# A change to a kernel

A Trainium2 kernel in raw Bass. Each change is traced through the code before it is run; then its result is given, and at the end why.

## The inputs

From the reference program:

~~~python
kernel_name = 'mk_flamingo_gated_d1_seqx_r8_4ef6cb'
~~~

The reference program's inputs, by name, type and shape:

~~~text
x: float32 [32, 128, 128]
ctx_1024: float32 [32, 120, 128]
mask_Bx1x1xS2_ik0: int32 [32, 1, 1, 120]
g_xattn: float32 [1]
g_ffn: float32 [1]
L0_xattn_Wq: float32 [128, 128]
L0_xattn_bq: float32 [128]
L0_xattn_Wk: float32 [128, 128]
L0_xattn_bk: float32 [128]
L0_xattn_Wv: float32 [128, 128]
L0_xattn_bv: float32 [128]
L0_ffn_w_up: float32 [512, 128]
L0_ffn_w_down: float32 [128, 512]
~~~

## The kernel

This version passes the check below. Parts that the changes do not touch are left out, as marked.

~~~python
from contextlib import ExitStack
import concourse.bass as bass
from concourse import mybir
F32 = mybir.dt.float32
F32R = mybir.dt.float32r
BF16 = mybir.dt.bfloat16
I32 = mybir.dt.int32
ALU = mybir.AluOpType
ACT = mybir.ActivationFunctionType
AX = mybir.AxisListType
B, S, D = 32, 128, 128
KV = 120
H, HD = 16, 8
F = 512
NB = 4
QUADS = B // NB
R = 4
PAIRS = 2
J = 4
FC = F // 128
LN_EPS = 1e-5
RMS_EPS = 1e-8
SCALE = float(HD) ** -0.5
VC = 32
MASKED_SCORE = -1e30
MASKED_EXP = -1e38
def flamingo_kernel(nc, x, context, mask, g_xattn, g_ffn, wq, bq, wk, bk, wv, bv, w_up, w_down, out):
    ctx = ExitStack()
    with ctx:
        def sb(name, shape, dt=F32):
            return ctx.enter_context(nc.sbuf_tensor(name, shape, dt))
        def psum(name, shape):
            return ctx.enter_context(nc.psum_tensor(name, shape, F32))
        def sem(name):
            return ctx.enter_context(nc.semaphore(name))
# ... lines 36 to 51 left out
        exp_bias_quad = [sb(f"exp_bias_quad{p}", [KV, NB]) for p in range(2)]
        mask_all = sb("mask_all", [QUADS, NB * KV], I32)
        masked = sb("masked", [QUADS, NB * KV])
        masked_rows = sb("masked_rows", [2, QUADS, NB * KV])
        minus_half = sb("minus_half", [128, B + 1])
        half = sb("half", [128, B + 1])
# ... lines 58 to 113 left out
        ps_o = psum("ps_o", [128, 512])
        ps_p = psum("ps_p", [128, 512])
        k_bank = [ps_k[:, r * 512:(r + 1) * 512] for r in range(R)]
        abs_total = ps_o[:, 3 * S:3 * S + 2]
        turned_max = ps_o[:, 2 * S:3 * S]
        ld_x = [sem(f"ld_x{p}") for p in range(2)]
        ld_x_late = [sem(f"ld_x_late{p}") for p in range(2)]
        ld_w = [sem(f"ld_w{n}") for n in range(3)]
        ld_masks = sem("ld_masks")
# ... lines 123 to 134 left out
        vzero_ok = sem("vzero_ok")
        vones_ok = sem("vones_ok")
        pad_ok = [sem(f"pad_ok{p}") for p in range(2)]
        tanh_ok = sem("tanh_ok")
# ... lines 139 to 155 left out
        xt_ps = sem("xt_ps")
        xt_ok = sem("xt_ok")
        ct_ps = sem("ct_ps")
        ct_ok = sem("ct_ok")
        q_ps = sem("q_ps")
        q_ok = sem("q_ok")
        k_ps = sem("k_ps")
        k_ok = sem("k_ok")
        v_ps = sem("v_ps")
        v_ok = sem("v_ok")
# ... lines 166 to 182 left out
        x2_ok = sem("x2_ok")
        stats2_ok = sem("stats2_ok")
        moments2_ok = sem("moments2_ok")
        gap_ok = sem("gap_ok")
        root_ok = sem("root_ok")
        den2_ok = sem("den2_ok")
        scale2_ok = sem("scale2_ok")
        abs_ok = sem("abs_ok")
        abs_ps = sem("abs_ps")
        thresh_ok = sem("thresh_ok")
        neg_ok = sem("neg_ok")
        tern_ok = sem("tern_ok")
        ternt_ps = sem("ternt_ps")
        ternt_ok = sem("ternt_ok")
        y_ok = sem("y_ok")
        yt_ps = sem("yt_ps")
        yhi_ok = sem("yhi_ok")
        ylo_ok = sem("ylo_ok")
        up_ps = sem("up_ps")
        gelu_ok = sem("gelu_ok")
        sq_ok = sem("sq_ok")
        sqsum_ok = sem("sqsum_ok")
        down_ps = sem("down_ps")
        ssq_ps = sem("ssq_ps")
        meansq_ok = sem("meansq_ok")
        rms_ok = sem("rms_ok")
        rmse_ok = sem("rmse_ok")
        pairs_ok = sem("pairs_ok")
        rinv_ok = sem("rinv_ok")
        res_ok = sem("res_ok")
        st_out = sem("st_out")
        EXP0, O0, X20 = 1, 1, 1
        GELU0, SUM0, MEANSQ0, RES0 = FC, 1, 1, NB
        XT, CT, QP, KP, VP = "x", "context", "Q", "K", "V"
        before_products = {0: XT, 1: QP, 2: KP}
        after_products = {0: CT, 3: VP}
        early_query = (1, 2)
        first_tasks = ((CT, 0, ps_p[:]), (KP, 0, k_bank[1]), (XT, 0, k_bank[0]), (QP, 0, k_bank[3]),
                       (VP, 0, k_bank[2]), (CT, 1, k_bank[0]), (XT, 1, k_bank[1]), (KP, 1, ps_p[:]))
        by_vector = ((CT, 1), (XT, 1))
        spare_pair = ps_k[:, 2 * 512:4 * 512]
        def by_dimension(ap):
            return ap.rearrange("p (r n i) -> p r i n", r=R, n=R)
        SEGMENTS = (slice(0, B + 1 - 2 * NB), slice(B + 1 - 2 * NB, B + 1 - NB), slice(B + 1 - NB, B + 1))
        block = ctx.enter_context(nc.Block())
        def quads(eng, step):
            with eng.Fori(0, QUADS // 2 - 1) as it:
                for par in range(2):
                    step(it, par, 2)
            step(QUADS // 2 - 1, 0, 1)
            step(QUADS // 2 - 1, 1, 0)
        def quads_deep(eng, step):
            with eng.Fori(0, QUADS // 2 - 2) as it:
                for par in range(2):
                    step(it, par, 4)
            for last in range(4):
                step(QUADS // 2 - 2 + last // 2, last % 2, 3 - last)
        def spread_pairs(eng, par):
            for u in range(PAIRS):
                eng.dma_start(q_pairs[par][0::2, u, :].bitcast(F32), q_all[64 * u:64 * u + 64, :]) \
                    .then_inc(first_ok[par], 16)
        def spread_diag(eng, par, blocks=range(R)):
            for n in blocks:
                eng.dma_start(q_diag[par][n::R, n, :], q_all[n::R, :]).then_inc(diag_ok[par], 16)
        @block.sync
        def _(sp):
            def load_x(q, loaded):
                sp.dma_start(xs[:, bass.ds(q * NB + 1, NB), :], x[bass.ds(q * NB, NB)].rearrange("b s d -> s b d")) \
                    .then_inc(loaded, 16)
            def load_context(q, par):
                sp.dma_start(context_in[:, par], context[bass.ds(q * NB, NB)].rearrange("b k d -> k b d")) \
                    .then_inc(ld_ctx[par], 16)
# ... lines 255 to 265 left out
            def spread_keys(q, par, u):
                sp.wait_ge(k_ok, q + 1)
                for n in range(R):
                    sp.dma_start(k_pairs[par][2 * n::2 * R, u, n, :].bitcast(F32),
                                 k_all[par][64 * u + n:64 * u + 64:R, :]).then_inc((first_ok, rest_ok)[u][par], 16)
            def spread_mask(q, par):
                sp.dma_start(k_pairs[par][1::64].bitcast(F32).rearrange("p u n c -> p (u n) c"),
                             masked_rows[:, bass.ds(q, 1), :].to_broadcast([2, PAIRS * R, NB * KV])) \
                    .then_inc(first_ok[par], 16)
# ... lines 275 to 277 left out
            sp.dma_start(v_bias[:], bv.rearrange("(o n) -> o n", o=1).to_broadcast([128, D])).then_inc(ld_v_bias, 16)
            load_x(2, ld_x_late[0])
            sp.wait_ge(pad_ok[0], 3)
            spread_keys(0, 0, 0)
# ... lines 282 to 285 left out
            spread_diag(sp, 0, (3,))
            load_x(3, ld_x_late[1])
            sp.wait_ge(ct_ps, 1)
            load_context(2, 0)
# ... lines 290 to 299 left out
            sp.dma_start(wd_raw[:], w_down).then_inc(ld_ffn, 16)
            def step(k, par, ahead):
                q = 2 * k + par
                if ahead >= 4:
                    sp.wait_ge(xt_ps, q + 3)
                    load_x(q + 4, ld_x_late[par])
                if ahead >= 3:
                    sp.wait_ge(ct_ps, q + 2)
                    load_context(q + 3, 1 - par)
                if ahead >= 2:
                    sp.wait_ge(q_ok, q + 3)
                    spread_pairs(sp, par)
                    spread_keys(q + 2, par, 0)
                    spread_mask(q + 2, par)
                    spread_keys(q + 2, par, 1)
                    spread_diag(sp, par)
            quads_deep(sp, step)
            with sp.Fori(0, QUADS - 1) as q:
                sp.wait_ge(res_ok, RES0 + NB * (q + 1))
                sp.dma_start(out[bass.ds(q * NB, NB)].rearrange("b s d -> s b d"),
                             xs[:, bass.ds(q * NB + 1, NB), :]).then_inc(st_out, 16)
            for b in (B - NB, B - NB // 2):
                sp.wait_ge(res_ok, RES0 + b + NB // 2)
                sp.dma_start(out[b:b + NB // 2].rearrange("b s d -> s b d"), xs[:, b + 1:b + 1 + NB // 2, :]) \
                    .then_inc(st_out, 16)
            sp.wait_ge(st_out, 16 * (QUADS + 1))
        @block.gpsimd
        def _(pool):
# ... lines 328 to 335 left out
            def deviations(q):
                pool.wait_ge(vareps_ok, q + 1)
                pool.tensor_tensor(rstd[:], var_eps[:], minus_half[:, 0:NB], ALU.pow).then_inc(rstd_ok, 1)
            def add_bias(q):
                pool.wait_ge(xn_ok, NB * (q + 1))
                pool.tensor_tensor(xs[:, bass.ds(q * NB + 1, NB), :], xs[:, bass.ds(q * NB + 1, NB), :],
                                   gated_bias[:].rearrange("p (o n) -> p o n", o=1).to_broadcast([S, NB, D]),
                                   ALU.add).then_inc(xb_ok, 1)
            def exp_biases(q, par):
                pool.tensor_copy(exp_bias_quad[par][:], exp_bias[:, bass.ds(q * NB, NB)]).then_inc(bquad_ok, 1)
            def value_ones(par):
                pool.memset(bass.AP(v_blocks[par], 16, [[NB * H * VC, KV], [2 * VC, NB * H // 2], [VC + 1, 2]]), 1.0) \
                    .then_inc(vones_ok, 1)
            def pad_keys(n):
                cols = slice(n * PAIRS * R * NB * KV // 2, (n + 1) * PAIRS * R * NB * KV // 2)
                pool.memset(k_rows[1][:, cols].bitcast(F32), 0.0).then_inc(pad_ok[1], 1)
# ... lines 352 to 370 left out
            def roots(n):
                cols = SEGMENTS[n]
                pool.wait_ge(moments2_ok, 5 * n + 4)
                pool.tensor_tensor(root[:, cols], var2[:, cols], half[:, cols], ALU.pow).then_inc(root_ok, 1)
                pool.wait_ge(moments2_ok, 5 * n + 5)
                pool.tensor_tensor(root_eps[:, cols], var2_eps[:, cols], half[:, cols], ALU.pow) \
                    .then_inc(root_ok, 1)
            def step(k, par, ahead):
                q = 2 * k + par
                if ahead:
                    pool.wait_ge(exp_ok, PAIRS * NB * q + EXP0)
                    exp_biases(q + 1, 1 - par)
                if ahead < 2:
                    roots(1 - ahead)
                if ahead >= 3:
                    deviations(q + 3)
                    add_bias(q + 3)
            quads_deep(pool, step)
            roots(2)
            def stage(k, par, ahead):
                q = 2 * k + par
                pool.wait_ge(meansq_ok, MEANSQ0 + q + 1)
                pool.tensor_tensor(rms[:], mean_sq[:], half[:, 0:NB], ALU.pow).then_inc(rms_ok, 1)
                pool.wait_ge(rms_ok, q + 1)
                pool.tensor_tensor(rms_eps[:], rms[:], eps[:], ALU.add).then_inc(rmse_ok, 1)
            quads(pool, stage)
        @block.scalar
        def _(act):
# ... lines 399 to 405 left out
            def weights_out(n, done):
                act.wait_ge(wt_ps, done)
                act.activation(w_t[:, n, :].rearrange("p (r i n) -> p r i n", r=R, n=R),
                               by_dimension(k_bank[n][:, 0:D]), ACT.Copy).then_inc(wt_ok, 1)
            def evacuate(task, q, par, bank):
                if task == XT:
                    act.wait_ge(xt_ps, q + 1)
                    act.activation(xn_t[:], bank, ACT.Copy).then_inc(xt_ok, 1)
                elif task == CT:
                    act.wait_ge(ct_ps, q + 1)
                    act.activation(context_t[:].rearrange("p b k -> p (b k)"), bank[:, 0:NB * KV], ACT.Copy) \
                        .then_inc(ct_ok, 1)
                elif task == QP:
                    act.wait_ge(q_ps, q + 1)
                    act.activation(q_all[:], bank, ACT.Identity, bias=qk_bias[:, 0:1]).then_inc(q_ok, 1)
                elif task == KP:
                    act.wait_ge(k_ps, q + 1)
                    act.activation(k_all[par][:], bank[:, 0:NB * KV], ACT.Identity, bias=qk_bias[:, 1:2]) \
                        .then_inc(k_ok, 1)
                else:
                    act.wait_ge(vzero_ok, 1 + par)
                    act.wait_ge(v_ps, q + 1)
                    act.activation(bass.AP(v_blocks[par], 0, [[NB * H * VC, KV], [2 * VC, NB * H // 2],
                                                              [VC + HD, 2], [1, HD]]),
                                   bank[0:KV].rearrange("p (m a i) -> p m a i", a=2, i=HD), ACT.Copy) \
                        .then_inc(v_ok, 1)
            weights_out(1, 1)
            for task, q, bank in first_tasks:
                if (task, q) == (KP, 0):
                    act.wait_ge(bias_ps, 1)
                    act.activation(qk_bias[:], k_bank[3][:, 0:2], ACT.Copy).then_inc(bias_ok, 1)
                    weights_out(0, 2)
                    act.wait_ge(bias_ok, 1)
                if (task, q) not in by_vector:
                    evacuate(task, q, q, bank)
                if (task, q) == (XT, 0):
                    act.wait_ge(ld_gates, 32)
                    act.activation(tanh_g[:], gates[:], ACT.Tanh).then_inc(tanh_ok, 1)
                    act.wait_ge(wt_ps, 3)
                    act.wait_ge(tanh_ok, 1)
                    act.activation(w_t[:, 2, :], k_bank[2][:, 0:D], ACT.Copy, scale=tanh_g[:, 0:1]).then_inc(wt_ok, 1)
                if (task, q) == (QP, 0):
                    act.wait_ge(pad_ok[0], 3)
                    act.wait_ge(q_ok, 1)
                    spread_pairs(act, 0)
                    spread_diag(act, 0, (0, 1, 2))
            act.activation(ident_b[:], ident[:], ACT.Copy).then_inc(ident_b_ok, 1)
            act.wait_ge(diag_ok[0], 16 * R)
            act.wait_ge(first_ok[0], 16 * (R + 1 + PAIRS))
            evacuate(QP, 1, 1, ps_p[:])
            act.activation(gelu_warm[:], tanh_g[:, 0:1], ACT.Exp).then_inc(exp_ok, EXP0)
            def high_part(q, par):
                act.wait_ge(yt_ps, q + 1)
                act.activation(y_hi[par][:], ps_p[:], ACT.Copy).then_inc(yhi_ok, 1)
            def out_of_bank(t):
                act.wait_ge(o_ps, O0 + t)
                act.activation(att_t[:].rearrange("p a s -> p (a s)"), ps_o[:, 0:2 * S], ACT.Copy).then_inc(o_ok, 1)
            def maxima_to_rows():
                act.activation(max_rows[:], turned_max, ACT.Copy).then_inc(maxrows_ok, 1)
            act.wait_ge(maxt_ps, 1)
            maxima_to_rows()
            def step(k, par, ahead):
                q = 2 * k + par
                for b in range(NB):
                    t = NB * q + b
                    if b == 0:
                        act.wait_ge(bquad_ok, q + 1)
                    act.wait_ge(st_ps, t + 1)
                    late = (b - 1) % NB
                    more = ahead >= (2 if b else 1)
                    for u in range(PAIRS):
                        act.activation(probs[b % 2][:, 2 * u:2 * u + 2].rearrange("p r n s -> p (r n s)"),
                                       ps_k[0:KV, u * 1024:(u + 1) * 1024], ACT.Exp,
                                       bias=exp_bias_quad[par][:, b:b + 1], scale=SCALE).then_inc(exp_ok, 1)
                        if u == 0 and more and late == 0:
                            evacuate(XT, q + 2, par, ps_p[:])
                    if more and late == 1:
                        act.wait_ge(diag_ok[1 - par], 16 * R * (k + par + 1))
                        evacuate(QP, q + 2, par, ps_p[:])
                    if more and late == 2:
                        evacuate(KP, q + 2, par, ps_p[:])
                    if ahead == 0 and b == 0:
                        act.wait_ge(ternt_ps, 1)
                        act.activation(wu_t[:], ps_p[:], ACT.Copy).then_inc(ternt_ok, 1)
                    if ahead == 0 and b == 1:
                        act.wait_ge(ternt_ps, 2)
                        act.activation(wd_t[:].rearrange("p c d -> p (c d)"), ps_p[:], ACT.Copy, scale=tanh_g[:, 1:2]) \
                            .then_inc(ternt_ok, 1)
                    if ahead == 0 and b > 1:
                        high_part(b - 2, b - 2)
                    if ahead == 0 and b == 3:
                        act.activation(gelu_warm[:], tanh_g[:, 0:1], ACT.Gelu)
                    out_of_bank(t)
                    if ahead or b < 3:
                        maxima_to_rows()
                    if more and late == 0:
                        evacuate(CT, q + 2, par, ps_p[:])
                    if more and late == 3:
                        evacuate(VP, q + 1, 1 - par, ps_p[:])
            quads(act, step)
            out_of_bank(B)
            def gelus(q, par):
                for c in range(FC):
                    act.wait_ge(up_ps, FC * q + c + 1)
                    act.activation(act_h[par][:, c, :], k_bank[c], ACT.Gelu).then_inc(gelu_ok, 1)
            def square(q, par):
                act.wait_ge(sqsum_ok, SUM0 + q)
                for c in range(FC):
                    act.wait_ge(gelu_ok, GELU0 + FC * q + c + 1)
                    act.activation(squares[:, c, :], act_h[par][:, c, :], ACT.Square).then_inc(sq_ok, 1)
            gelus(0, 0)
            square(0, 0)
            def stage(k, par, ahead):
                q = 2 * k + par
                if ahead:
                    gelus(q + 1, 1 - par)
                if ahead == 2:
                    high_part(q + 2, par)
                if ahead:
                    square(q + 1, 1 - par)
            quads(act, stage)
        @block.tensor
        def _(pe):
            def warm_up(n, bank=ps_q):
                for _ in range(n):
                    pe.matmul(bank[:, 0:128], ident[:], ident[:], start=True, stop=True)
            pe.wait_ge(ident_ok, 1)
            warm_up(6)
            def turn_raw(n):
                pe.wait_ge(ld_w[n], 16)
                pe.transpose(k_bank[n][:, 0:D], w_raw[:, n, :], ident[:]).then_inc(wt_ps, 1)
            turn_raw(1)
            warm_up(5)
            turn_raw(0)
            turn_raw(2)
            def prepare(task, q, k, par, bank):
                if task == XT:
                    pe.wait_ge(xn_ok, NB * (q + 1))
                    for b in range(NB):
                        mm = pe.transpose(bank[:, b * S:(b + 1) * S], xn[:, b, :], ident[:])
                    mm.then_inc(xt_ps, 1)
                elif task == CT:
                    pe.wait_ge(ld_ctx[par], 16 * (k + 1))
                    for b in range(NB):
                        mm = pe.transpose(bank[:, b * KV:(b + 1) * KV], context_in[:, par, b, :], ident[0:KV, 0:KV])
                    mm.then_inc(ct_ps, 1)
                elif task == QP:
                    pe.wait_ge(xt_ok, q + 1)
                    pe.matmul(bank, w_t[:, 0, :], xn_t[:], start=True, stop=True).then_inc(q_ps, 1)
                elif task == KP:
                    pe.wait_ge(ct_ok, q + 1)
                    pe.matmul(bank[:, 0:NB * KV], w_t[:, 1, :], context_t[:].rearrange("p b k -> p (b k)"),
                              start=True, stop=True).then_inc(k_ps, 1)
                else:
                    pe.wait_ge(ct_ok, q + 1)
                    for b in range(NB):
                        mm = pe.matmul(bank[0:KV, b * D:(b + 1) * D], context_t[:, b, :], w_t[:, 2, :],
                                       start=True, stop=True)
                    mm.then_inc(v_ps, 1)
            def by_query(b, par, u, banks=ps_q[:]):
                for s in range(2):
                    rows = slice(64 * s, 64 * s + 64)
                    mm = pe.matmul(banks[:, s * 512:s * 512 + R * KV], q_pairs[par][rows, u, b * S:(b + 1) * S],
                                   k_pairs[par][rows, u, :, b * KV:(b + 1) * KV], start=True, stop=True)
                mm.then_inc(s_ps, 1)
            def by_key(b, par):
                for r in range(R):
                    rows = slice(32 * r, 32 * r + 32)
                    pe.matmul(k_bank[r][0:KV], k_all[par][rows, b * KV:(b + 1) * KV],
                              q_diag[par][rows, :, b * S:(b + 1) * S], start=True, stop=False)
            def turn_maxima(b):
                for r in range(R):
                    mm = pe.matmul(turned_max[32 * r:32 * r + 32], neg_max[b % 2][:, r, :], ident_b[:], start=True, stop=True)
                return mm
            def shift():
                for n in range(R):
                    for r in range(R):
                        rows = slice(32 * r, 32 * r + R)
                        mm = pe.matmul(k_bank[r][0:KV, n * S:(n + 1) * S], row_of[rows, n, :], max_rows[rows, :],
                                       start=False, stop=(n == R - 1))
                mm.then_inc(st_ps, 1)
            def products(b, par, u):
                for a in range(2):
                    for j in range(J):
                        h = 8 * u + 2 * j + a
                        mm = pe.matmul(ps_o[32 * j:32 * j + 32, u * S:(u + 1) * S], v_blocks[par][:, b, h, :],
                                       probs[b % 2][:, h // R, h % R, :], start=(a == 0), stop=(a == 1))
                return mm
            def turn_back(t):
                pe.wait_ge(o_ok, t + 1)
                for n in range(2):
                    mm = pe.transpose(ps_o[:, n * S:(n + 1) * S], att_t[:, n, :], ident[:])
                mm.then_inc(t_ps, 1)
            for task, q, bank in first_tasks:
                if (task, q) == (KP, 0):
                    pe.wait_ge(ld_qk_bias, 32)
                    pe.wait_ge(ident_d_ok, 1)
                    pe.matmul(k_bank[3][:, 0:2], ident_d[:], qk_bias_raw[:], start=True, stop=True).then_inc(bias_ps, 1)
                    pe.wait_ge(wt_ok, 1)
                elif (task, q) == (XT, 0):
                    pe.wait_ge(wt_ok, 2)
                elif (task, q) == (QP, 0):
                    pe.wait_ge(maskf_ok, 1)
                    pe.transpose(ps_o[0:KV, 0:B], mask_rows_f[:], ident[0:B, 0:B]).then_inc(maskt_ps, 1)
                    pe.wait_ge(bias_ok, 1)
                    warm_up(2)
                elif (task, q) == (VP, 0):
                    pe.wait_ge(wt_ok, 3)
                elif (task, q) == (XT, 1):
                    pe.wait_ge(k_ok, 1)
                    warm_up(2)
                prepare(task, q, 0, q, bank)
                if (task, q) == (CT, 0):
                    warm_up(3)
            warm_up(4)
            def first_of_quad(npar, times):
                pe.wait_ge(first_ok[npar], 16 * (R + 1 + PAIRS) * times)
            def rest_of_quad(npar, times):
                pe.wait_ge(rest_ok[npar], 16 * R * times)
            def diag_of_quad(npar, times):
                pe.wait_ge(diag_ok[npar], 16 * R * times)
            first_of_quad(0, 1)
            by_query(0, 0, 0)
            pe.wait_ge(k_ok, 2)
            prepare(QP, 1, 0, 1, ps_p[:])
            rest_of_quad(0, 1)
            pe.wait_ge(v_ok, 1)
            by_query(0, 0, 1, spare_pair)
            pe.wait_ge(max_ok, 1)
            by_query(1, 0, 0)
            pe.wait_ge(ident_b_ok, 1)
            pe.wait_ge(expb_ok, 1)
            pe.wait_ge(max_ok, 2)
            turn_maxima(0).then_inc(maxt_ps, 1)
            diag_of_quad(0, 1)
            by_key(0, 0)
            pe.wait_ge(rowof_ok, 1)
            pe.wait_ge(maxrows_ok, 1)
            shift()
            pe.wait_ge(max_ok, 3)
            by_query(1, 0, 1)
            pe.wait_ge(q_ok, 2)
            prepare(VP, 1, 0, 1, ps_p[:])
            pe.wait_ge(ones_ok, 1)
            for n in range(2):
                pe.matmul(ps_o[:, n * S:(n + 1) * S], ones[:], ones[:], start=True, stop=True)
            pe.wait_ge(max_ok, 4)
            turn_maxima(1).then_inc(o_ps, O0)
            by_query(2, 0, 0)
            pe.wait_ge(max_ok, 5)
            by_query(2, 0, 1)
            def turn_weights(n):
                pe.wait_ge(tern_ok, n + 1)
                for c in range(FC):
                    mm = pe.transpose(ps_p[:, c * 128:(c + 1) * 128], tern[:, n, c * 128:(c + 1) * 128], ident[:])
                mm.then_inc(ternt_ps, 1)
            def turn_y(q):
                pe.wait_ge(y_ok, NB * (q + 1))
                for b in range(NB):
                    mm = pe.transpose(ps_p[:, b * S:(b + 1) * S], y[:, b, :], ident[:])
                mm.then_inc(yt_ps, 1)
            def next_task(task, q, k, par):
                if task == XT:
                    pe.wait_ge(v_ok, q)
                elif task == CT:
                    pe.wait_ge(xt_ok, q + 1)
                elif task == QP:
                    pe.wait_ge(ct_ok, q + 1)
                elif task == KP:
                    pe.wait_ge(q_ok, q + 1)
                else:
                    pe.wait_ge(k_ok, q + 1)
                prepare(task, q, k, par, ps_p[:])
            def step(k, par, ahead):
                q = 2 * k + par
                for b in range(NB):
                    t = NB * q + b
                    pars = [(par + (b + n) // NB) % 2 for n in range(4)]
                    more = [ahead or b + n < NB for n in range(4)]
                    pe.wait_ge(exp_ok, EXP0 + PAIRS * (t + 1))
                    if more[1]:
                        if b == 3:
                            diag_of_quad(pars[1], k + par + 1)
                        by_key((b + 1) % NB, pars[1])
                        pe.wait_ge(maxrows_ok, t + 2)
                        shift()
                    if more[2]:
                        pe.wait_ge(max_ok, PAIRS * (t + 3))
                    if more[3] and b in early_query:
                        if b == 1:
                            first_of_quad(pars[3], k + par + 1)
                        by_query((b + 3) % NB, pars[3], 0)
                    if ahead == 1 and b == 0:
                        pe.wait_ge(o_ok, t + 1)
                        pe.wait_ge(abs_ok, 2)
                        pe.matmul(abs_total, ones[:], abs_sum[:], start=True, stop=True).then_inc(abs_ps, 1)
                    turn_back(t)
                    if b in before_products and ahead >= 2:
                        next_task(before_products[b], q + 2, k + 1, par)
                    if ahead == 1 and b == 3:
                        pe.wait_ge(v_ok, QUADS)
                        turn_weights(0)
                    if ahead == 0 and b == 0:
                        pe.wait_ge(ternt_ok, 1)
                        turn_weights(1)
                    if ahead == 0 and b == 1:
                        pe.wait_ge(ternt_ok, 2)
                        turn_y(0)
                    if ahead == 0 and b == 2:
                        pe.wait_ge(ylo_ok, 1)
                        turn_y(1)
                    if more[3] and b not in early_query:
                        if b == 1:
                            first_of_quad(pars[3], k + par + 1)
                        by_query((b + 3) % NB, pars[3], 0)
                    pe.wait_ge(att_ok, t + 1)
                    if b == 0:
                        pe.wait_ge(v_ok, q + 1)
                    for u in range(PAIRS):
                        mm = products(b, par, u)
                    if more[2]:
                        mm = turn_maxima(b + 2)
                    mm.then_inc(o_ps, 1)
                    if b in after_products and ahead >= 2:
                        next_task(after_products[b], q + 2, k + 1, par)
                    if more[3]:
                        if b == 1:
                            rest_of_quad(pars[3], k + par + 1)
                        pe.wait_ge(max_ok, PAIRS * (t + 3) + 1)
                        by_query((b + 3) % NB, pars[3], 1)
            quads(pe, step)
            def up(q, par):
                pe.wait_ge(yhi_ok, q + 1)
                pe.wait_ge(ylo_ok, q + 1)
                for c in range(FC):
                    w = wu_t[:, c * 128:(c + 1) * 128]
                    pe.wait_ge(gelu_ok, FC * q + c + 1)
                    pe.matmul(k_bank[c], w, y_hi[par][:], start=True, stop=False)
                    pe.matmul(k_bank[c], w, y_lo[par][:], start=False, stop=True).then_inc(up_ps, 1)
            def sum_squares(q, par):
                pe.wait_ge(sqsum_ok, SUM0 + q + 1)
                pe.wait_ge(meansq_ok, MEANSQ0 + q)
                for b in range(NB):
                    mm = pe.matmul(ps_o[:, b:b + 1], square_sum[:, par, b * S:(b + 1) * S], ones[:, 0:1],
                                   start=True, stop=True)
                mm.then_inc(ssq_ps, 1)
            def down(q, par, n):
                pe.wait_ge(gelu_ok, GELU0 + FC * (q + 1))
                pe.wait_ge(res_ok, RES0 + NB * (q - 1) + 2 * (n + 1))
                for b in (2 * n, 2 * n + 1):
                    for c in range(FC):
                        mm = pe.matmul(ps_q[:, n * 512 + (b % 2) * D:n * 512 + (b % 2 + 1) * D],
                                       act_h[par][:, c, b * S:(b + 1) * S], wd_t[:, c, :],
                                       start=(c == 0), stop=(c == FC - 1))
                mm.then_inc(down_ps, 1)
            up(0, 0)
            turn_back(B)
            pe.wait_ge(att_ok, B + 1)
            def stage(k, par, ahead):
                q = 2 * k + par
                if ahead:
                    up(q + 1, 1 - par)
                if ahead == 2:
                    turn_y(q + 2)
                down(q, par, 0)
                sum_squares(q, par)
                down(q, par, 1)
            quads(pe, stage)
        @block.vector
        def _(dve):
            def measure_x(q, loaded, times, batches):
                dve.wait_ge(loaded, 16 * times)
                for b in batches:
                    dve.bn_stats(stats[:, b, :], xs[:, q * NB + b + 1, :]).then_inc(stats_ok, 1)
            def moments_of_x(q):
                for b in range(NB):
                    dve.bn_aggr(moments[:, b, :], stats[:, b, :]).then_inc(moments_ok, 1)
                dve.wait_ge(moments_ok, NB * (q + 1))
                dve.tensor_scalar(var_eps[:], moments[:, :, 1], LN_EPS, None, ALU.add).then_inc(vareps_ok, 1)
            def normalise(q, batches):
                dve.wait_ge(rstd_ok, q + 1)
                dve.wait_ge(xt_ps, q)
                for b in batches:
                    dve.tensor_scalar(xn[:, b, :], xs[:, q * NB + b + 1, :], moments[:, b, 0:1],
                                      rstd[:, b:b + 1], ALU.subtract, ALU.mult).then_inc(xn_ok, 1)
            def maximum(t, b, u, banks=ps_q[:]):
                dve.wait_ge(s_ps, PAIRS * t + u + 1)
                dve.tensor_reduce(neg_max[b % 2][:, 2 * u:2 * u + 2, 0:R],
                                  banks.rearrange("p (r c) -> p r c", r=2)[:, :, 0:R * KV]
                                  .rearrange("p r (n k) -> p r n k", n=R),
                                  AX.X, ALU.max, negate=True).then_inc(max_ok, 1)
            turned = ps_o[:, 0:2 * S].rearrange("p (m c) -> p m c", c=VC)
            def finish(t):
                dve.wait_ge(t_ps, t + 1)
                dve.reciprocal(inv_den[:].rearrange("p (m a) -> p m a", a=2), turned[:, :, 2 * HD:2 * HD + 2]) \
                    .then_inc(den_ok, 1)
                dve.wait_ge(den_ok, t + 1)
                dve.tensor_tensor(att[:].rearrange("p (m a i) -> p m a i", a=2, i=HD),
                                  turned[:, :, 0:2 * HD].rearrange("p m (a i) -> p m a i", a=2),
                                  inv_den[:].rearrange("p (m a o) -> p m a o", a=2, o=1).to_broadcast([S, H // 2, 2, HD]),
                                  ALU.mult).then_inc(att_ok, 1)
            def residual(t):
                dve.wait_ge(att_ok, t + 1)
                dve.tensor_tensor(xs[:, t, :], xs[:, t, :], att[:], ALU.add).then_inc(x2_ok, 1)
            def measure(t):
                dve.wait_ge(x2_ok, X20 + t + 1)
                dve.bn_stats(stats2[:, t], xs[:, t, :]).then_inc(stats2_ok, 1)
# ... lines 813 to 817 left out
            dve.wait_ge(ld_x[0], 16)
            measure_x(0, ld_x[0], 1, range(NB))
            dve.wait_ge(stats_ok, NB)
            moments_of_x(0)
            dve.wait_ge(ld_mask_all, 16)
            dve.tensor_scalar(masked[:], mask_all[:], 0.0, MASKED_SCORE, ALU.is_equal, ALU.mult).then_inc(masked_ok, 1)
# ... lines 824 to 826 left out
            for b in range(NB):
                dve.tensor_scalar(xn[:, b, :], xs[:, b + 1, :], moments[:, b, 0:1],
                                  rstd[:, b:b + 1], ALU.subtract, ALU.mult).then_inc(xn_ok, 1)
            measure_x(1, ld_x[1], 1, range(NB))
            dve.wait_ge(stats_ok, 2 * NB)
            moments_of_x(1)
            dve.tensor_reduce(row_sum[:], ident[:].rearrange("p (r c) -> p c r", r=R)[:, 0:R], AX.X, ALU.add) \
                .then_inc(rowsum_ok, 1)
            dve.memset(mean_gap[:], 0.0).then_inc(gelu_ok, GELU0)
            dve.memset(xs[:, 0, :], 0.0).then_inc(x2_ok, X20)
            dve.wait_ge(maskt_ps, 1)
            dve.tensor_scalar(exp_bias[:], ps_o[0:KV, 0:B], 0.0, MASKED_EXP, ALU.is_equal, ALU.mult).then_inc(expb_ok, 1)
            normalise(1, range(NB))
            dve.wait_ge(v_ps, 1)
            dve.wait_ge(ct_ps, 2)
            dve.tensor_copy(context_t[:].rearrange("p b k -> p (b k)"), k_bank[0][:, 0:NB * KV]).then_inc(ct_ok, 1)
            dve.wait_ge(q_ps, 1)
            dve.wait_ge(xt_ps, 2)
            dve.tensor_copy(xn_t[:], k_bank[1]).then_inc(xt_ok, 1)
            measure_x(2, ld_x_late[0], 1, range(NB))
            dve.wait_ge(stats_ok, 3 * NB)
            moments_of_x(2)
            dve.wait_ge(rowsum_ok, 1)
            dve.tensor_copy(row_of[:], row_sum[:].rearrange("p (n o) -> p n o", o=1).to_broadcast([128, R, KV])) \
                .then_inc(rowof_ok, 1)
            dve.wait_ge(maxzero_ok, 2)
            maximum(0, 0, 0)
            dve.wait_ge(tanh_ok, 1)
            dve.wait_ge(ld_v_bias, 16)
            dve.tensor_scalar(gated_bias[:], v_bias[:], tanh_g[:, 0:1], None, ALU.mult).then_inc(gbias_ok, 1)
            maximum(0, 0, 1, spare_pair)
            maximum(1, 1, 0)
            normalise(2, (0, 1))
            maximum(1, 1, 1)
            normalise(2, (2, 3))
            maximum(2, 2, 0)
            maximum(2, 2, 1)
            dve.wait_ge(x2_ok, X20)
            raws = [wu_raw[:].rearrange("p c d -> p (c d)"), wd_raw[:]]
            def weight_sum(n):
                dve.wait_ge(ld_ffn, 32)
                dve.tensor_reduce(abs_sum[:, n:n + 1], raws[n], AX.X, ALU.add, apply_absolute_value=True) \
                    .then_inc(abs_ok, 1)
            def thresholds():
                dve.wait_ge(abs_ps, 1)
                dve.tensor_scalar(thresh[:], abs_total, 1.0 / (F * D), 0.5, ALU.mult, ALU.mult).then_inc(thresh_ok, 1)
                dve.tensor_scalar(neg_thresh[:], abs_total, 1.0 / (F * D), -0.5, ALU.mult, ALU.mult) \
                    .then_inc(thresh_ok, 1)
            def weights_below():
                dve.wait_ge(thresh_ok, 2)
                for n in range(2):
                    dve.tensor_scalar(tern_neg[:, n, :], raws[n], neg_thresh[:, n:n + 1], None, ALU.is_lt).then_inc(neg_ok, 1)
            def ternary_weights(n):
                dve.wait_ge(neg_ok, n + 1)
                dve.scalar_tensor_tensor(out=tern[:, n, :], in0=raws[n], scalar=thresh[:, n:n + 1],
                                         in1=tern_neg[:, n, :], op0=ALU.is_gt, op1=ALU.subtract) \
                    .then_inc(tern_ok, 1)
            def moments_of(n):
                cols = SEGMENTS[n]
                dve.wait_ge(stats2_ok, cols.stop)
                even, odd = stats2[:, cols, 0], stats2[:, cols, 1]
                dve.tensor_tensor(mean2[:, cols], even[:, :, 1], odd[:, :, 1], ALU.add).then_inc(moments2_ok, 1)
                dve.tensor_tensor(mean_gap[:, cols], even[:, :, 1], odd[:, :, 1], ALU.subtract).then_inc(moments2_ok, 1)
                dve.tensor_tensor(var2[:, cols], even[:, :, 2], odd[:, :, 2], ALU.add).then_inc(moments2_ok, 1)
                dve.wait_ge(moments2_ok, 5 * n + 3)
                dve.tensor_scalar(mean2[:, cols], mean2[:, cols], 0.5, None, ALU.mult).then_inc(gap_ok, 1)
                dve.scalar_tensor_tensor(out=mean_gap[:, cols], in0=mean_gap[:, cols], scalar=0.25,
                                         in1=mean_gap[:, cols], op0=ALU.mult, op1=ALU.mult).then_inc(gap_ok, 1)
                dve.wait_ge(gap_ok, 2 * n + 2)
                dve.scalar_tensor_tensor(out=var2[:, cols], in0=var2[:, cols], scalar=1.0 / D, in1=mean_gap[:, cols],
                                         op0=ALU.mult, op1=ALU.add).then_inc(moments2_ok, 1)
                dve.wait_ge(moments2_ok, 5 * n + 4)
                dve.tensor_scalar(var2_eps[:, cols], var2[:, cols], LN_EPS, None, ALU.add).then_inc(moments2_ok, 1)
            def scales_of(n):
                cols = SEGMENTS[n]
                dve.wait_ge(root_ok, 2 * n + 2)
                dve.scalar_tensor_tensor(out=ffn_den[:, cols], in0=root_eps[:, cols], scalar=RMS_EPS,
                                         in1=root[:, cols], op0=ALU.mult, op1=ALU.add).then_inc(den2_ok, 1)
                dve.wait_ge(den2_ok, n + 1)
                dve.reciprocal(ffn_scale[:, cols], ffn_den[:, cols]).then_inc(scale2_ok, 1)
            def norm(q):
                for b in range(NB):
                    dve.tensor_scalar(y[:, b, :], xs[:, q * NB + b + 1, :],
                                      mean2[:, bass.ds(q * NB + b + 1, 1)], ffn_scale[:, bass.ds(q * NB + b + 1, 1)],
                                      ALU.subtract, ALU.mult).then_inc(y_ok, 1)
            def low_part(q, par):
                dve.wait_ge(yhi_ok, q + 1)
                dve.tensor_tensor(y_lo[par][:], ps_p[:], y_hi[par][:].bitcast(F32), ALU.subtract).then_inc(ylo_ok, 1)
            def step(k, par, ahead):
                q = 2 * k + par
                for b in range(NB):
                    t = NB * q + b
                    if ahead == 1 and b == 0:
                        dve.wait_ge(t_ps, t + 1)
                        thresholds()
                    finish(t)
                    if b == 1:
                        dve.wait_ge(xb_ok, q + 1)
                    if b not in early_query:
                        residual(t)
                    if ahead or b < 1:
                        maximum(t + 3, b + 3, 0)
                    if b in early_query:
                        residual(t)
                    if ahead >= 3 and b == 0:
                        measure_x(q + 3, ld_x_late[1 - par], k + par + 1, (0, 1))
                    if ahead >= 3 and b == 3:
                        normalise(q + 3, (2, 3))
                    if ahead >= 3 and b == 1:
                        dve.wait_ge(stats_ok, NB * (q + 4))
                    if ahead or b < 1:
                        maximum(t + 3, b + 3, 1)
                    measure(t)
                    if ahead >= 3 and b == 0:
                        measure_x(q + 3, ld_x_late[1 - par], k + par + 1, (2, 3))
                    if ahead >= 3 and b == 1:
                        moments_of_x(q + 3)
                    if ahead >= 3 and b == 2:
                        normalise(q + 3, (0, 1))
                    if ahead == 2 and b < 2:
                        weight_sum(b)
                    if ahead == 1 and b == 0:
                        weights_below()
                    if ahead == 1 and b == 1:
                        moments_of(0)
                    if ahead == 1 and b == 2:
                        ternary_weights(0)
                    if ahead == 1 and b == 3:
                        ternary_weights(1)
                        scales_of(0)
                        dve.wait_ge(scale2_ok, 1)
                        norm(0)
                    if ahead == 0 and b == 1:
                        moments_of(1)
                        dve.wait_ge(yt_ps, 1)
                        norm(1)
                    if ahead == 0 and b == 2:
                        low_part(0, 0)
                        scales_of(1)
                        dve.wait_ge(yt_ps, 2)
                        norm(2)
                    if ahead == 0 and b == 3:
                        low_part(1, 1)
            quads_deep(dve, step)
            dve.memset(thresh[:], 0.0).then_inc(sqsum_ok, SUM0)
            dve.memset(rms_inv[:], 0.0).then_inc(res_ok, RES0)
            dve.memset(mean_sq[:], 0.0).then_inc(meansq_ok, MEANSQ0)
            finish(B)
            residual(B)
            measure(B)
            moments_of(2)
            def add_squares(q, par):
                for n in range(2):
                    dve.wait_ge(sq_ok, FC * q + 2 * n + 2)
                    dve.tensor_tensor(pair_sum[:, n, :], squares[:, 2 * n, :], squares[:, 2 * n + 1, :], ALU.add) \
                        .then_inc(pairs_ok, 1)
                dve.wait_ge(pairs_ok, 2 * q + 2)
                dve.tensor_tensor(square_sum[:, par, :], pair_sum[:, 0, :], pair_sum[:, 1, :], ALU.add) \
                    .then_inc(sqsum_ok, 1)
            def mean_squares(q):
                dve.wait_ge(ssq_ps, q + 1)
                dve.tensor_scalar(mean_sq[:], ps_o[:, 0:NB], 1.0 / F, None, ALU.mult) \
                    .then_inc(meansq_ok, 1)
            def next_norm(q):
                dve.wait_ge(yt_ps, q)
                norm(q)
# ... lines 993 to 998 left out
            def stage(k, par, ahead):
# ... lines 1000 to 1017 left out
                if ahead >= 4:
                    next_norm(q + 4)
            quads_deep(dve, stage)
_INS = ["x", "ctx_1024", "mask_Bx1x1xS2_ik0", "g_xattn", "g_ffn", "L0_xattn_Wq", "L0_xattn_bq", "L0_xattn_Wk",
        "L0_xattn_bk", "L0_xattn_Wv", "L0_xattn_bv", "L0_ffn_w_up", "L0_ffn_w_down"]
def kernel(**inputs):
# ... lines 1024 to 1028 left out
    for name in _INS:
# ... lines 1030 to 1033 left out
        args.append(nc.dram_tensor(f"in_{name}", a.shape, mybir.dt.from_np(a.dtype), kind="ExternalInput").ap())
    out = nc.dram_tensor("out_0", (B, S, D), F32, kind="ExternalOutput").ap()
# ... lines 1036 to 1039 left out
~~~

## The check

Each version is built for the chip and then run in the instruction-level simulator with its race detector on. The run must end, and the outputs must be finite and agree with the reference within bounds. A version can fail by a data race, a semaphore race, a deadlock, NaN or inf, wrong values, a read of memory that it has not written, or a refusal by the build. The simulator fills memory that was never written with NaN and refuses most reads of bytes that still belong to an earlier tile. The race detector takes semaphore waits and drains, with what follows from them, as order. Queue order serves between TensorE's matmuls and transposes, except in the row-tile case below; on another engine it does not order a compute instruction's write after an earlier compute instruction's read, whatever the distance. It also counts as data races, when nothing orders them, two engines on one PSUM bank and 32-partition quadrant, reads included; two matmuls from different row tiles of one tiling mode into one bank and quadrant; and two Pool instructions in which different Q7 cores both read or both write the same 16 partitions, the cores being counted from each operand's start partition. A wait on an engine's compute instruction covers its earlier compute instructions. Most reads of SBUF or PSUM bytes last written under another tensor's name are refused, padding included.

## Change 1, to the kernel above

~~~diff
--- before.py
+++ after.py
@@ -214,8 +214,8 @@
         EXP0, O0, X20 = 1, 1, 1
         GELU0, SUM0, MEANSQ0, RES0 = FC, 1, 1, NB
         XT, CT, QP, KP, VP = "x", "context", "Q", "K", "V"
-        before_products = {0: XT, 1: QP, 2: KP}
-        after_products = {0: CT, 3: VP}
+        before_products = {0: (VP, 1), 1: (QP, 2), 2: (KP, 2), 3: (XT, 3)}
+        after_products = {0: (CT, 2)}
         early_query = (1, 2)
         first_tasks = ((CT, 0, ps_p[:]), (KP, 0, k_bank[1]), (XT, 0, k_bank[0]), (QP, 0, k_bank[3]),
                        (VP, 0, k_bank[2]), (CT, 1, k_bank[0]), (XT, 1, k_bank[1]), (KP, 1, ps_p[:]))
@@ -472,12 +472,14 @@
                         act.wait_ge(bquad_ok, q + 1)
                     act.wait_ge(st_ps, t + 1)
                     late = (b - 1) % NB
-                    more = ahead >= (2 if b else 1)
+                    more = ahead >= 2
                     for u in range(PAIRS):
                         act.activation(probs[b % 2][:, 2 * u:2 * u + 2].rearrange("p r n s -> p (r n s)"),
                                        ps_k[0:KV, u * 1024:(u + 1) * 1024], ACT.Exp,
                                        bias=exp_bias_quad[par][:, b:b + 1], scale=SCALE).then_inc(exp_ok, 1)
-                        if u == 0 and more and late == 0:
+                        if u == 0 and ahead >= 1 and late == 0:
+                            evacuate(VP, q + 1, 1 - par, ps_p[:])
+                        if u == 0 and ahead >= 2 and late == 3:
                             evacuate(XT, q + 2, par, ps_p[:])
                     if more and late == 1:
                         act.wait_ge(diag_ok[1 - par], 16 * R * (k + par + 1))
@@ -500,8 +502,6 @@
                         maxima_to_rows()
                     if more and late == 0:
                         evacuate(CT, q + 2, par, ps_p[:])
-                    if more and late == 3:
-                        evacuate(VP, q + 1, 1 - par, ps_p[:])
             quads(act, step)
             out_of_bank(B)
             def gelus(q, par):
@@ -645,7 +645,7 @@
             pe.wait_ge(max_ok, 3)
             by_query(1, 0, 1)
             pe.wait_ge(q_ok, 2)
-            prepare(VP, 1, 0, 1, ps_p[:])
+            prepare(XT, 2, 1, 0, ps_p[:])
             pe.wait_ge(ones_ok, 1)
             for n in range(2):
                 pe.matmul(ps_o[:, n * S:(n + 1) * S], ones[:], ones[:], start=True, stop=True)
@@ -666,15 +666,15 @@
                 mm.then_inc(yt_ps, 1)
             def next_task(task, q, k, par):
                 if task == XT:
+                    pe.wait_ge(k_ok, q)
+                elif task == VP:
+                    pe.wait_ge(xt_ok, min(q + 2, QUADS))
+                elif task == CT:
                     pe.wait_ge(v_ok, q)
-                elif task == CT:
-                    pe.wait_ge(xt_ok, q + 1)
                 elif task == QP:
                     pe.wait_ge(ct_ok, q + 1)
-                elif task == KP:
+                else:
                     pe.wait_ge(q_ok, q + 1)
-                else:
-                    pe.wait_ge(k_ok, q + 1)
                 prepare(task, q, k, par, ps_p[:])
             def step(k, par, ahead):
                 q = 2 * k + par
@@ -700,8 +700,9 @@
                         pe.wait_ge(abs_ok, 2)
                         pe.matmul(abs_total, ones[:], abs_sum[:], start=True, stop=True).then_inc(abs_ps, 1)
                     turn_back(t)
-                    if b in before_products and ahead >= 2:
-                        next_task(before_products[b], q + 2, k + 1, par)
+                    if b in before_products and ahead >= before_products[b][1]:
+                        task, later = before_products[b]
+                        next_task(task, q + later, k + (par + later) // 2, (par + later) % 2)
                     if ahead == 1 and b == 3:
                         pe.wait_ge(v_ok, QUADS)
                         turn_weights(0)
@@ -726,14 +727,16 @@
                     if more[2]:
                         mm = turn_maxima(b + 2)
                     mm.then_inc(o_ps, 1)
-                    if b in after_products and ahead >= 2:
-                        next_task(after_products[b], q + 2, k + 1, par)
+                    if b in after_products and ahead >= after_products[b][1]:
+                        task, later = after_products[b]
+                        next_task(task, q + later, k + (par + later) // 2, (par + later) % 2)
                     if more[3]:
                         if b == 1:
                             rest_of_quad(pars[3], k + par + 1)
                         pe.wait_ge(max_ok, PAIRS * (t + 3) + 1)
                         by_query((b + 3) % NB, pars[3], 1)
-            quads(pe, step)
+            pe.wait_ge(vones_ok, 2)
+            quads_deep(pe, step)
             def up(q, par):
                 pe.wait_ge(yhi_ok, q + 1)
                 pe.wait_ge(ylo_ok, q + 1)
@@ -861,6 +864,7 @@
             normalise(2, (2, 3))
             maximum(2, 2, 0)
             maximum(2, 2, 1)
+            measure_x(3, ld_x_late[1], 1, range(NB))
             dve.wait_ge(x2_ok, X20)
             raws = [wu_raw[:].rearrange("p c d -> p (c d)"), wd_raw[:]]
             def weight_sum(n):
@@ -928,20 +932,20 @@
                         maximum(t + 3, b + 3, 0)
                     if b in early_query:
                         residual(t)
+                    if ahead >= 4 and b == 3:
+                        measure_x(q + 4, ld_x_late[par], k + 2, (0, 1))
+                    if ahead >= 3 and b == 2:
+                        normalise(q + 3, (2, 3))
                     if ahead >= 3 and b == 0:
-                        measure_x(q + 3, ld_x_late[1 - par], k + par + 1, (0, 1))
-                    if ahead >= 3 and b == 3:
-                        normalise(q + 3, (2, 3))
-                    if ahead >= 3 and b == 1:
                         dve.wait_ge(stats_ok, NB * (q + 4))
                     if ahead or b < 1:
                         maximum(t + 3, b + 3, 1)
                     measure(t)
+                    if ahead >= 4 and b == 3:
+                        measure_x(q + 4, ld_x_late[par], k + 2, (2, 3))
                     if ahead >= 3 and b == 0:
-                        measure_x(q + 3, ld_x_late[1 - par], k + par + 1, (2, 3))
+                        moments_of_x(q + 3)
                     if ahead >= 3 and b == 1:
-                        moments_of_x(q + 3)
-                    if ahead >= 3 and b == 2:
                         normalise(q + 3, (0, 1))
                     if ahead == 2 and b < 2:
                         weight_sum(b)
~~~

### Trace

1. Hunks in order.
- The tables become (task, quads ahead): VP+1, QP+2, KP+2 and XT+3 before the products at b = 0 to 3, and CT+2 after them at b = 0.
- ScalarE: VP(q+1) leaves ps_p at b = 1 after the first Exp, XT(q+2) at b = 0; the old VP place goes.
- TensorE prologue: XT(2) replaces VP(1) in ps_p.
- `next_task` has new waits, one of them `min(q + 2, QUADS)`. Both call sites pass computed q, k and par.
- TensorE waits `vones_ok` 2 and runs `quads_deep`.
- VectorE: `measure_x(3)` joins the prologue; `measure_x(q+4)` runs at b = 3, moments at b = 0, normalise at b = 1 and 2.

2. Loop ranges. `quads_deep` loops k = 0, 1 (q = 0..3) with ahead 4, then runs q = 4, 5, 6, 7 unrolled with ahead 3, 2, 1, 0. XT(q+3) under ahead >= 3 gives XT(3..7), with XT(2) in the prologue. CT, QP and KP give 2..7 and VP gives 1..7. ScalarE's `quads` has ahead 2 for q = 0..5, so it evacuates XT 2..7 and VP 1..7. The counts match.

3. Is ps_p overwritten before it is read? TensorE order is QP1, XT2 (after `q_ok` 2), VP1 (`xt_ok` 3), CT2 (`v_ok` 2), QP2 (`ct_ok` 3), KP2 (`q_ok` 3), XT3 (`k_ok` 3), VP2 (`xt_ok` 4). Each intended value names the previous evacuation. At q = 6 there is no XT before VP7, so `xt_ok` 8 does not cover the KP7 read. The wait `exp_ok >= EXP0 + PAIRS*(t+1)` at t = 24 is on a ScalarE instruction issued after the KP7 evacuation at t = 23, which closes that.

4. context_t and xn_t. VP(q+1) reads context_t before CT(q+2) is even transposed, and the evacuation waits `ct_ps`. XT(q+3) is transposed after QP(q+2) has read xn_t, and its evacuation waits `xt_ps`. Both are ordered.

5. v_blocks. VP(q+1) writes `v_blocks[1 - par]` after `v_ps`, which follows the products of t = 4q-1 in TensorE order. `wait_ge(v_ok, q + 1)` guards the first products of each quad. The `vones_ok` 2 wait needs both `value_ones` calls, which lie in left-out lines.

6. Does CT at b = 0 block itself? It waits `v_ok >= q+2`, met by ScalarE at t = 4q+1. ScalarE needs `st_ps >= 4q+2` there, given by `shift()` earlier in TensorE step 4q, and `out_of_bank(4q)` needs only step 4q-1's `o_ps`. There is no cycle.

7. VectorE buffers. `measure_x(3)` overwrites stats after `moments_of_x(2)` waited `moments_ok` 12. At q = 0 `stats_ok` 16 is met by the prologue; at q = 4 the value 32 is met by measure 7 from q = 3. `ld_x_late[par]` with times k+2: x4 is the second load of [0], x5 the second of [1], x6 the third of [0]. These agree.

8. moments and xn. `moments_of_x(q+3)` overwrites moments that `normalise(q+2, (2, 3))` read. `finish(4q)` waits `t_ps`, whose transpose comes after XT(q+2), which waited for all those `xn_ok` increments. That orders it, q = 0 included through XT(2). xn itself is guarded by `wait_ge(xt_ps, q)`. var_eps is guarded by the earlier `rstd_ok` wait.

9. Prologue XT(2) waits `xn_ok` 12, behind `maximum(1, 1, 1)`, whose scores come from `by_query(1, 0, 1)` just before it on TensorE. The chain closes.

10. XT(q+3) at b = 3 waits `xn_ok` 4(q+4). VectorE finishes that at b = 2, after `rstd_ok` q+4 from Pool, which needs only `vareps_ok` from b = 0. Nothing there depends on b = 3.

11. How is `pe.wait_ge(xt_ok, min(q + 2, QUADS))` evaluated inside `Fori`? There `it` is a run-time loop value: `q = 2 * k + par` is an expression, and the kernel uses the Python integer `ahead` for every loop-stage decision. Python's `min(expr, 8)` must decide `8 < expr` once, while the code is traced. A comparison of a run-time value builds a condition object, in the way `rv < n` is handed to an If; it has no truth per trip. No run-time minimum is emitted.

12. Consequence. An object that counts as true makes `min` return 8, so TensorE waits `xt_ok >= 8` at q = 0, b = 0. By then `xt_ok` can be only 3: XT0, XT1 and XT2. XT3 is issued by TensorE itself at b = 3, behind this wait. ScalarE goes on to t = 1 and waits `v_ps` 2 for VP1, VectorE waits for later scores, and nothing increments further. If the object refuses a truth value, the build stops instead. Only a false result would give the intended q+3. The unrolled calls at q = 4, 5, 6 use integers and give 7, 8, 8, as intended.

13. Weighing. Buffers, banks and counts close under the intended values. The weak place is the Python `min` over a loop expression. A constant 8 would stop every schedule on the first trip. A refusal while tracing is second, and a pass needs the comparison to resolve to false. The forecast is a hang at the first VP task of the loop.

Verdict before the run: it deadlocks (chance of passing: 32 in 100).

### Result

The version passed the check. It also gave the right result on a Trainium2 chip.

## Why change 1 passed

A near version failed with a data race:

~~~text
RaceCondition: Single-core race (core 0)
READ(v_blocks0) without proper synchronization with prior op WRITE(v_blocks0) which is Pool instruction #19, but this READ is only synchronized with Pool instructions through #18.
Prior Instruction I-315 :  PL Memset wait:S[vzero_ok]>=1 out=[dt.float32@v_blocks0_set+16:[[2048, 120], [64, 32], [33, 2]]] mode=Const constant=1065353216  update:S[vones_ok]++1
[cut]
~~~

From that version to this one:

~~~diff
--- before.py
+++ after.py
@@ -736,4 +736,5 @@
                         pe.wait_ge(max_ok, PAIRS * (t + 3) + 1)
                         by_query((b + 3) % NB, pars[3], 1)
+            pe.wait_ge(vones_ok, 2)
             quads_deep(pe, step)
             def up(q, par):
~~~

The easiest place to break is the first `products` read of the constant ones in `v_blocks[0]`. Pool writes them in `value_ones`, and `v_ok` counts ScalarE's evacuation of values, not that memset. In the near version the read was synchronized with Pool only through #18, while the memset is #19. The sole differing line is `pe.wait_ge(vones_ok, 2)`, which makes TensorE wait for both memsets before its loop.

The kernel before the change had no such printed wait at its loop. There, XT(2) came before the first products and waited `v_ok` 2, whose VP(1) evacuation waits `vzero_ok` 2. That probably carried the order past #19, but the Pool lines placing the memsets are left out. The change moves XT(2) to the prologue without that wait. VP(1) is now evacuated at ScalarE's t = 1, and CT(2) takes the `v_ok` 2 wait after the first products, so the old link comes too late.

The rule, from the stated check, is that a read needs a wait or a drain, with what follows from them, covering the writer.

The other risk, `min(q + 2, QUADS)`, held. Inside the loop VP needs `xt_ok` 3, 4, 5, 6, all below 8. Only the unrolled VP(7) needs the cap.

The trace in hindsight. Step 11 went wrong: that the comparison "builds a condition object" was assumed from how `rv < n` feeds an If. No printed line or skill page supports that for Python's `min` here. By step 12's own argument a constant 8 could never pass, so the run rules it out. Python's `min` returns one of its two operands, so the comparison resolved to false. The printed code did show that the cap never binds in the loop, since q + 2 there is at most 6. That made the intended value plausible and left no basis for ranking a hang first.

Step 5 met `vones_ok` but asked only whether the wait could be satisfied. It never asked which old order it replaced: XT's former `pe.wait_ge(v_ok, q)`.

Step 10 says Pool needs only `vareps_ok`. Pool's step first waits `exp_ok` at 8q + 1 as well, already met by earlier quads, so its finding stands.

To carry over. When a task moves across the first use of a buffer, list what its removed waits ordered indirectly, here Pool's constant ones, and check that a new wait covers that writer. Do not forecast a hang from an assumed evaluation of a loop expression.
